# A change to a kernel

A Trainium2 kernel in raw Bass for eight cores. Each change is traced through the code before it is run; then its result is given, and at the end why.

## The inputs

From the reference program:

~~~python
kernel_name = 'mk_sandwich_d1_jaxref_1024_85deba'
def setup_inputs(seed: int = 0):
    np.random.seed(seed)
    _w = jnp.asarray
    def _L0_attn_setup():
        import jax, jax.numpy as jnp
        import numpy as np
        B, S, D = (4, 2048, 1024)
        KD, VD = (1024, 1024)
        key = jax.random.key(seed)
        ks = jax.random.split(key, 9)
        sc_in = 1.0 / np.sqrt(D)
        sc_v = 1.0 / np.sqrt(VD)
        return {'x': jax.random.normal(ks[0], (B, S, D), dtype=jnp.float32), 'Wq': jax.random.normal(ks[1], (KD, D), dtype=jnp.float32) * sc_in, 'bq': jax.random.normal(ks[2], (KD,), dtype=jnp.float32) * 0.01, 'Wk': jax.random.normal(ks[3], (KD, D), dtype=jnp.float32) * sc_in, 'bk': jax.random.normal(ks[4], (KD,), dtype=jnp.float32) * 0.01, 'Wv': jax.random.normal(ks[5], (VD, D), dtype=jnp.float32) * sc_in, 'bv': jax.random.normal(ks[6], (VD,), dtype=jnp.float32) * 0.01, 'Wo': jax.random.normal(ks[7], (D, VD), dtype=jnp.float32) * sc_v, 'bo': jax.random.normal(ks[8], (D,), dtype=jnp.float32) * 0.01}
    _L0_attn_in = _L0_attn_setup()
    def _L0_ffn_setup():
        import jax, jax.numpy as jnp
        import numpy as np
        INT4_QMAX = 7.0
        def simulate_quantize_int4(w):
            scale = jnp.max(jnp.abs(w)) / INT4_QMAX
            q = jnp.clip(jnp.round(w / scale), -8.0, 7.0)
            return q * scale
        key = jax.random.key(seed)
        k_x, k_w, k_bias, k_a, k_b = jax.random.split(key, 5)
        d_in, features, rank = (1024, 1024, 16)
        x = jax.random.normal(k_x, (4, 8192, d_in), dtype=jnp.float32)
        kernel = jax.random.normal(k_w, (d_in, features), dtype=jnp.float32)
        bias = jax.random.normal(k_bias, (features,), dtype=jnp.float32)
        a = jax.random.normal(k_a, (d_in, rank), dtype=jnp.float32) * (1.0 / np.sqrt(d_in))
        b = jax.random.normal(k_b, (rank, features), dtype=jnp.float32) * 0.01
        return {'x': x, 'kernel': kernel, 'bias': bias, 'a': a, 'b': b}
    _L0_ffn_in = _L0_ffn_setup()
    _d = {
        "L0_attn_x": _L0_attn_in["x"],
        "L0_attn_Wq": _L0_attn_in["Wq"],
        "L0_attn_bq": _L0_attn_in["bq"],
        "L0_attn_Wk": _L0_attn_in["Wk"],
        "L0_attn_bk": _L0_attn_in["bk"],
        "L0_attn_Wv": _L0_attn_in["Wv"],
        "L0_attn_bv": _L0_attn_in["bv"],
        "L0_attn_Wo": _L0_attn_in["Wo"],
        "L0_attn_bo": _L0_attn_in["bo"],
        "L0_ffn_kernel": _L0_ffn_in["kernel"],
        "L0_ffn_bias": _L0_ffn_in["bias"],
        "L0_ffn_a": _L0_ffn_in["a"],
        "L0_ffn_b": _L0_ffn_in["b"],
    }
    _x0 = _d["L0_attn_x"]
    _d["L0_attn_x"] = jax.random.normal(jax.random.fold_in(jax.random.key(seed), 1), (16, 4096, 1024), dtype=_x0.dtype)
    del _x0
    return _d
~~~

## The kernel

This version passes the check below. Parts that the changes do not touch are left out, as marked.

~~~python
import numpy as np
from contextlib import ExitStack
import concourse.bass as bass
import concourse.mybir as mybir
from concourse.bass_utils import run_bass_kernel_spmd
F32 = mybir.dt.float32
BF16 = mybir.dt.bfloat16
AF = mybir.ActivationFunctionType
ALU = mybir.AluOpType
AX = mybir.AxisListType
D = 1024
SEQ = 4096
NSEQ = 2
EPS = 1e-5
NEGBIG = -1.0e30
MAGIC = 12582912.0
AORD = [(1, g) for g in range(7, -1, -1)] + [(0, g) for g in range(7, -1, -1)]
NA = 4 * len(AORD)
def a_steps():
    out = [("WL", k, 1) for k in range(4)] + [("T", n) for n in range(4)]
    out += [("WL", k, 1) for k in range(4, 8)] + [("WL", k, 0) for k in range(8)] + [("BO",)]
    out += [("C", k, 1) for k in range(8)] + [("J", n) for n in range(4)] + [("C", k, 0) for k in range(8)]
# ... lines 23 to 67 left out
ASTEPS = a_steps()
JDONE = {_n: _i + 1 for _i, _n in enumerate(st[1] for st in ASTEPS if st[0] == "J")}
BORD = [(0, t) for t in (19, 31, 10, 30, 0, 29, 11, 28, 1, 27, 12, 26, 2, 25, 13, 24, 3, 23, 14, 22, 4, 21, 9, 20, 5, 18, 8, 17,
# ... lines 71 to 73 left out
FIRST = {}
# ... lines 75 to 77 left out
LAST = {_g: max(_i for _i, (_s, _t) in enumerate(BORD) if _s == 0 and _t >= 4 * _g) for _g in range(8)}
RELOAD = {}
# ... lines 80 to 82 left out
def pieces(i):
    n = BORD[i][1] + 1
    return [(0, n)] if n <= 12 else [(0, n // 2), (n // 2, n)]
NB = len(BORD)
NPC = [len(pieces(i)) for i in range(NB)]
CP = [sum(NPC[:i]) for i in range(NB + 1)]
NCH = [(t + 4) // 4 for _, t in BORD]
CS = [sum(NCH[:i]) for i in range(NB + 1)]
def slot_of(seq, g):
    return g if seq == 0 else 7 - g
def pair_ring():
    uses = [("u", 0)]
    for st in ASTEPS:
        if st[0] == "bo":
            uses.append(("bo", 0))
        elif st[0] in ("N", "V"):
            uses.append((st[0], st[1]))
    return uses
PUSE = pair_ring()
PNUM = {k: n for n, k in enumerate(PUSE)}
def build_nc():
    nc = bass.Bass("TRN2", target_bir_lowering=False, dynamic_dma_scratch_size=1024)
    x_in = nc.dram_tensor("x", [NSEQ, SEQ, D], F32, kind="ExternalInput").ap()
    w_h = {n: nc.dram_tensor(n, [D, D], F32, kind="ExternalInput").ap()
           for n in ("wq", "wk", "wv", "woT", "fk")}
    bc_h = {n: nc.dram_tensor(n, [128, 8], F32, kind="ExternalInput").ap() for n in ("bq", "bk", "bv")}
    bo_h = nc.dram_tensor("bo", [128, D], F32, kind="ExternalInput").ap()
    fbias_h = nc.dram_tensor("fbias", [1, D], F32, kind="ExternalInput").ap()
    fa_h = nc.dram_tensor("fa", [128, 128], F32, kind="ExternalInput").ap()
    fb_h = nc.dram_tensor("fb", [16, D], F32, kind="ExternalInput").ap()
    y_out = nc.dram_tensor("y", [NSEQ, SEQ, D], F32, kind="ExternalOutput").ap()
    g_scr = nc.dram_tensor("g_scr", [NSEQ, 32, 128, 1024], BF16, kind="Internal").ap()
    h_scr = nc.dram_tensor("h_scr", [8, 128, 4096], BF16, kind="Internal").ap()
    v_scr = nc.dram_tensor("v_scr", [8, 128, 4096], BF16, kind="Internal").ap()
    ident_f_h = nc.inline_tensor(np.eye(128, dtype=np.float32), "ident_f").ap()
# ... lines 118 to 121 left out
    with ExitStack() as ctx:
        ec = ctx.enter_context
        def sb(name, cols, dt, parts=128):
            return ec(nc.sbuf_tensor(name, [parts, cols], dt))
        def over(name, cols, dt):
            with nc.sbuf_tensor(name, [128, cols], dt) as t:
                pass
            return t
        with nc.sbuf_tensor("wqb", [128, 8192], BF16) as wqb, nc.sbuf_tensor("wkb", [128, 8192], BF16) as wkb:
            pass
        with nc.sbuf_tensor("wvb", [128, 8192], BF16) as wvb:
            pass
        with nc.sbuf_tensor("fbst", [128, 1024], F32) as fbst:
            pass
        hT = sb("hT", 8 * 4096, BF16)
        wst = over("wst", 16384, F32)
        V = sb("V", 8 * 4096, BF16)
        woTb = over("woTb", 8192, BF16)
        W = sb("W", 8192, BF16)
        with nc.sbuf_tensor("M", [128, 8192], BF16) as M:
            with nc.sbuf_tensor("hP", [128, 4096], BF16) as hP, nc.sbuf_tensor("bkB", [128, 1024], BF16) as bkB, \
                    nc.sbuf_tensor("bvB", [128, 1024], BF16) as bvB, nc.sbuf_tensor("bqb", [128, 8], BF16) as bqb:
                pass
            with nc.sbuf_tensor("N", [128, 8192], BF16) as N, nc.sbuf_tensor("Gst", [128, 4096], BF16) as Gst, \
                    nc.sbuf_tensor("u", [128, 1024], F32) as u, nc.sbuf_tensor("h", [128, 3072], BF16) as h:
                pass
        SA = sb("SA", 4096, F32)
        P = sb("P", 4096, BF16)
        PT = sb("PT", 2 * 4096, BF16)
        h2 = sb("h2", 2 * 1024, BF16)
        h2T = sb("h2T", 2 * 1024, BF16)
        ec(nc.sbuf_tensor("gap", [128, 1024], BF16))
        a_f = over("a_f", 128, F32)
        with nc.sbuf_tensor("junk", [128, 1024], BF16) as junk, nc.sbuf_tensor("boT", [128, 1024], F32) as boT:
            pass
        Gq = sb("Gq", 3 * 1024, BF16)
        xr = sb("xr", 4 * 1024, F32)
        mask = sb("mask", 128, F32)
        a_bf = sb("a_bf", 256, BF16)
        identf = over("identf", 128, F32)
        B4 = sb("B4", 1024, BF16)
        xaT = sb("xaT", 256, BF16)
        one16 = sb("one16", 1, F32)
        cq = sb("cq", 64, F32)
        st = sb("st", 4 * 64, F32)
        stA = sb("stA", 4 * 24, F32)
        g0 = sb("g0", 9, F32)
        fq = sb("fq", 32, F32)
        mhalf = sb("mhalf", 1, F32)
        onesf = sb("onesf", 128, F32, 1)
        bcol = sb("bcol", 24, F32)
        def ps(name, cols, dt):
            return ec(nc.psum_tensor(name, [128, cols], dt))
        S0, S1, S2, X0 = ps("S0", 512, F32), ps("S1", 512, F32), ps("S2", 512, F32), ps("X0", 512, F32)
        O = ps("O", 1024, F32)
        F = ps("F", 1024, F32)
        SR, PP = (S0, S1, S2), (O, F)
        MB = (S0[:], S1[:], S2[:], X0[:], O[:, 0:512], O[:, 512:1024], F[:, 0:512], F[:, 512:1024])
        def sem(name):
            return ec(nc.semaphore(name))
        cst_ld, fb_ld, bo_ld = sem("cst_ld"), sem("fb_ld"), sem("bo_ld")
        w_ld = [sem(f"w_ld{i}") for i in range(16)]
        bias_d, castq_d, castk_d, castv_d, casto_d, ones_d = (
            sem(n) for n in ("bias_d", "castq_d", "castk_d", "castv_d", "casto_d", "ones_d"))
        m_d, m_eva, m_evv, u_d, u_ev, gc_d, gc_ev, bo_d, bo_ev, n_d, n_ev = (
            sem(n) for n in ("m_d", "m_eva", "m_evv", "u_d", "u_ev", "gc_d", "gc_ev", "bo_d", "bo_ev", "n_d", "n_ev"))
        xa_ld = [sem(f"xa_ld{i}") for i in range(4)]
        a_bn, a_ag, a_ve, a_r, a_nb, h_d, c_d, c0_d = (
            sem(n) for n in ("a_bn", "a_ag", "a_ve", "a_r", "a_nb", "h_d", "c_d", "c0_d"))
        g_d, g_ev, v_d, v_ev = (sem(n) for n in ("g_d", "g_ev", "v_d", "v_ev"))
        gst_st = [sem(f"gst_st{i}") for i in range(4)]
        hs_st = [sem(f"hs_st{i}") for i in range(8)]
        vs_st = [sem(f"vs_st{i}") for i in range(8)]
        fm_d, fq_d, fs_d, fw_d, fz_d, fb4_d = (sem(n) for n in ("fm_d", "fq_d", "fs_d", "fw_d", "fz_d", "fb4_d"))
        gq_ld = [sem(f"gq_ld{i}") for i in range(3)]
        x_ld = [sem(f"x_ld{i}") for i in range(4)]
        y_st = [sem(f"y_st{i}") for i in range(4)]
        hl_ld = [sem(f"hl_ld{i}") for i in range(8)]
        vl_ld = [sem(f"vl_ld{i}") for i in range(8)]
        s_d, abs_d, mk_d, mx_d, mm_d, nm_d, exp_d, pv_d = (
            sem(n) for n in ("s_d", "abs_d", "mk_d", "mx_d", "mm_d", "nm_d", "exp_d", "pv_d"))
        ob_d, oa_d, oe_d, or_d, om_d, x1_d, xb_d, xg_d, r2_d, n2_d = (
            sem(n) for n in ("ob_d", "oa_d", "oe_d", "or_d", "om_d", "x1_d", "xb_d", "xg_d", "r2_d", "n2_d"))
        h2_d, xp_d, xa_ev, ff_d = (sem(n) for n in ("h2_d", "xp_d", "xa_ev", "ff_d"))
        hx_tr = [sem(f"hx_tr{i}") for i in range(4)]
        h2_tr = [sem(f"h2_tr{i}") for i in range(2)]
        pt_tr = [[sem(f"pt_tr{i}{p}") for p in range(2)] for i in range(2)]
        ol_d, ov_d, xv_d, fv_d, fb_d, fg_d, fr_d, fn_d, z_d, cf_d, y_d = (
            sem(n) for n in ("ol_d", "ov_d", "xv_d", "fv_d", "fb_d", "fg_d", "fr_d", "fn_d", "z_d", "cf_d", "y_d"))
        def pair_free(e, num):
            if num == 0:
                e.wait_ge(m_evv, 7)
                return
            if num == 1:
                e.wait_ge(m_eva, 8)
                e.wait_ge(m_evv, 8)
                return
            kind, i = PUSE[num - 2]
            if kind == "u":
# ... lines 221 to 225 left out
            else:
                e.wait_ge(v_ev, i + 1)
        def sA(n, lo, hi=None):
            b = (n % 4) * 24
            return stA[:, b + lo:b + (lo + 1 if hi is None else hi)]
        def sB(i, lo, hi=None):
            b = (i % 4) * 64
            return st[:, b + lo:b + (lo + 1 if hi is None else hi)]
        def xs(i):
            return xr[:, (i % 4) * 1024:(i % 4 + 1) * 1024]
        def hs(n):
            return hP[:, n * 1024:(n + 1) * 1024] if n < 4 else h[:, (n % 3) * 1024:(n % 3 + 1) * 1024]
        def a_slot(n):
            seq, g = AORD[n // 4]
            return g, 4 * g + n % 4
        block = ec(nc.Block())
        def tensor_prog(t):
            for k in range(8):
                t.wait_ge(castq_d, k + 1)
                t.wait_ge(castk_d, k + 1)
                for c in range(8):
                    mm = t.matmul(out=MB[c], lhsT=wqb[:, k * 1024 + c * 128:k * 1024 + (c + 1) * 128],
                                  rhs=wkb[:, k * 1024:k * 1024 + 512], start=(k == 0), stop=(k == 7))
                    if k == 7:
                        mm.then_inc(m_d, 1)
            for k in range(8):
                for c in range(8):
                    if k == 0:
                        t.wait_ge(m_evv if c % 2 else m_eva, c // 2 + 1)
                    mm = t.matmul(out=MB[c], lhsT=wqb[:, k * 1024 + c * 128:k * 1024 + (c + 1) * 128],
                                  rhs=wkb[:, k * 1024 + 512:k * 1024 + 1024], start=(k == 0), stop=(k == 7))
                    if k == 7:
                        mm.then_inc(m_d, 1)
            t.wait_ge(bias_d, 4)
            t.wait_ge(m_evv, 5)
# ... lines 261 to 264 left out
            for k in range(8):
                mm = t.matmul(out=S0[:, 8:9], lhsT=bkB[:, k * 128:(k + 1) * 128], rhs=bqb[:, k:k + 1],
                              start=(k == 0), stop=(k == 7))
            mm.then_inc(gc_d, 1)
            pair_free(t, 0)
            for hh in range(2):
                for k in range(8):
                    mm = t.matmul(out=O[:, hh * 512:(hh + 1) * 512], lhsT=bkB[:, k * 128:(k + 1) * 128],
                                  rhs=wqb[:, k * 1024 + hh * 512:k * 1024 + (hh + 1) * 512],
                                  start=(k == 0), stop=(k == 7))
            mm.then_inc(u_d, 1)
            for step in ASTEPS:
                tensor_a(t, *step)
# ... lines 278 to 286 left out
        def tensor_a(t, kind, a=0, c=0):
            if kind == "G":
# ... lines 289 to 299 left out
                if c == 0:
                    for k in range(4):
                        t.wait_ge(hx_tr[k], 16 * (a + 1))
                for dc in range(8):
                    mm = t.matmul(out=SR[n % 3][:], lhsT=M[:, dc * 1024 + c * 128:dc * 1024 + (c + 1) * 128],
                                  rhs=hT[:, g * 4096 + dc * 512:g * 4096 + (dc + 1) * 512],
                                  start=(dc == 0), stop=(dc == 7))
                mm.then_inc(g_d, 1)
            elif kind == "bo":
                num = PNUM["bo", 0]
                pair_free(t, num)
                t.wait_ge(casto_d, 8)
                for hh in range(2):
                    for k in range(8):
                        mm = t.matmul(out=PP[num % 2][:, hh * 512:(hh + 1) * 512], lhsT=bvB[:, k * 128:(k + 1) * 128],
                                      rhs=woTb[:, k * 1024 + hh * 512:k * 1024 + (hh + 1) * 512],
                                      start=(k == 0), stop=(k == 7))
                mm.then_inc(bo_d, 1)
            elif kind == "N":
                num = PNUM["N", a]
                pair_free(t, num)
                t.wait_ge(castv_d, 8)
                for k in range(8):
                    for hh in range(2):
                        mm = t.matmul(out=PP[num % 2][:, hh * 512:(hh + 1) * 512],
                                      lhsT=wvb[:, k * 1024 + a * 128:k * 1024 + (a + 1) * 128],
                                      rhs=woTb[:, k * 1024 + hh * 512:k * 1024 + (hh + 1) * 512],
                                      start=(k == 0), stop=(k == 7))
                mm.then_inc(n_d, 1)
            elif kind == "V":
                n = a
# ... lines 331 to 335 left out
                for dc in range(8):
                    for hh in range(2):
                        mm = t.matmul(out=PP[num % 2][:, hh * 512:(hh + 1) * 512],
                                      lhsT=hT[:, g * 4096 + dc * 512 + (n % 4) * 128:g * 4096 + dc * 512 + (n % 4 + 1) * 128],
                                      rhs=N[:, dc * 1024 + hh * 512:dc * 1024 + (hh + 1) * 512],
                                      start=(dc == 0), stop=(dc == 7))
                mm.then_inc(v_d, 1)
            elif kind == "Q":
                if a == 0:
                    t.wait_ge(fs_d, 1)
                    t.transpose(out=X0[0:1, 0:128], in_=fq[:, 8:9], identity=identf[:]).then_inc(fq_d, 1)
                else:
                    t.wait_ge(ones_d, 1)
# ... lines 349 to 351 left out
        def ffn_bank(i, hh):
            if i == NB - 3:
                return SR[hh][:]
            return (O if i == NB - 2 else F)[:, hh * 512:(hh + 1) * 512]
        def values_pair(i):
            return F if i == NB - 1 else O
        def pt_use(i, p):
            return sum(NPC[j] > p for j in range(i % 2, i, 2))
        def scores(t, i):
            seq, tile = BORD[i]
            t.wait_ge(gq_ld[i % 3], 16 * (i // 3 + 1))
            for c in range(NCH[i]):
# ... lines 364 to 366 left out
                if j < 3:
                    t.wait_ge(g_ev, 126 + j)
                else:
                    t.wait_ge(abs_d, j - 2)
                if seq and FIRST[seq, c] == i:
                    t.wait_ge(hl_ld[sl], 16)
                for dc in range(8):
                    mm = t.matmul(out=SR[(j + 2) % 3][:, 0:wd], lhsT=Gq[:, (i % 3) * 1024 + dc * 128:(i % 3) * 1024 + (dc + 1) * 128],
                                  rhs=hT[:, sl * 4096 + dc * 512:sl * 4096 + dc * 512 + wd],
                                  start=(dc == 0), stop=(dc == 7))
                mm.then_inc(s_d, 1)
        def values(t, i):
            seq, tile = BORD[i]
            if i == NB - 1:
                t.wait_ge(z_d, NB - 3)
            elif i:
                t.wait_ge(x1_d, i)
            else:
                t.wait_ge(v_ev, NA)
            for h0, h1 in ((0, 1), (1, 2)) if i == NB - 1 else ((0, 2),):
                for blk in range(tile + 1):
                    for p, (lo, hi) in enumerate(pieces(i)):
                        if blk == lo:
                            t.wait_ge(pt_tr[i % 2][p], 16 * (pt_use(i, p) + 1))
                    sl = slot_of(seq, blk // 4)
                    if seq and blk % 4 == 0 and FIRST[seq, blk // 4] == i:
                        t.wait_ge(vl_ld[sl], 16)
                    for hh in range(h0, h1):
                        mm = t.matmul(out=values_pair(i)[:, hh * 512:(hh + 1) * 512],
                                      lhsT=PT[:, (i % 2) * 4096 + blk * 128:(i % 2) * 4096 + (blk + 1) * 128],
                                      rhs=V[:, sl * 4096 + (blk % 4) * 1024 + hh * 512:sl * 4096 + (blk % 4) * 1024 + (hh + 1) * 512],
                                      start=(blk == 0), stop=(blk == tile))
                mm.then_inc(pv_d, 1)
        def ffn(t, i):
            o = (i % 2) * 1024
            t.wait_ge(h2_tr[i % 2], 16 * (i // 2 + 1))
            if i:
                t.wait_ge(xa_ev, i)
            for dc in range(8):
                q = 32 * (dc % 4)
                mm = t.matmul(out=X0[q:q + 32, 0:128], lhsT=a_bf[:, dc * 32:(dc + 1) * 32],
                              rhs=h2T[:, o + dc * 128:o + (dc + 1) * 128], start=(dc < 4), stop=(dc >= 4),
                              tile_position=(0, q))
            mm.then_inc(xp_d, 1)
            if i == NB - 3:
                t.wait_ge(abs_d, CS[NB])
            elif i > NB - 3:
                t.wait_ge(x1_d, i + 1)
            elif i:
                t.wait_ge(z_d, i)
            else:
                t.wait_ge(v_ev, NA)
                t.wait_ge(fw_d, 8)
                t.wait_ge(fb4_d, 1)
            for h0, h1 in ((0, 1), (1, 2)) if i == NB - 1 else ((0, 2),):
                for dc in range(8):
                    for hh in range(h0, h1):
                        t.matmul(out=ffn_bank(i, hh), lhsT=h2T[:, o + dc * 128:o + (dc + 1) * 128],
                                 rhs=W[:, dc * 1024 + hh * 512:dc * 1024 + (hh + 1) * 512], start=(dc == 0), stop=False)
                t.wait_ge(xa_ev, i + 1)
                for hh in range(h0, h1):
                    mm = t.matmul(out=ffn_bank(i, hh), lhsT=xaT[:, (i % 2) * 128:(i % 2 + 1) * 128],
                                  rhs=B4[:, hh * 512:(hh + 1) * 512], start=False, stop=True)
                mm.then_inc(ff_d, 1)
        def vector_prog(v):
            v.memset(a_bf[:], 0.0).then_inc(bias_d, 1)
# ... lines 433 to 437 left out
            for n in range(4):
                stats(v, n)
            v.wait_ge(cst_ld, 16 * 7)
            v.wait_ge(bias_d, 1)
            v.tensor_copy(out=a_bf.ap().rearrange("p (dc r) -> p dc r", r=32)[:, :, 0:16],
                          in_=a_f.ap().rearrange("p (dc r) -> p dc r", r=16)).then_inc(bias_d, 1)
            v.tensor_copy(out=bqb[:], in_=bcol[:, 0:8]).then_inc(bias_d, 1)
            for dst, c0 in ((bkB, 8), (bvB, 16)):
# ... lines 446 to 449 left out
            v.wait_ge(gc_d, 1)
            v.tensor_scalar_mul(out=g0[:], in0=S0[:, 0:9], scalar1=1.0 / 32.0).then_inc(gc_ev, 1)
            v.wait_ge(u_d, 1)
            v.tensor_scalar_mul(out=u[:], in0=O[:], scalar1=1.0 / 32.0).then_inc(u_ev, 1)
            for step in ASTEPS:
                vector_a(v, *step)
            for i in range(-1, NB):
                first = i + 1 >= NB or BORD[i + 1][1] < 2
                early = first or NCH[i + 1] <= 3
                here = i >= 2 and i < NB - 1
                if 0 <= i - 1:
                    attn_stats(v, i - 1)
                    if first and here:
                        xa_evac(v, i - 2)
                    attn_out(v, i - 1)
                    if early and not first and here:
                        xa_evac(v, i - 2)
                    attn_out2(v, i - 1)
                if i + 1 < NB:
                    row_max(v, i + 1, i - 2 if here and not early else None)
                if here:
                    ffn_out(v, i - 2)
            attn_stats(v, NB - 1)
            xa_evac(v, NB - 3)
            attn_out(v, NB - 1)
            attn_out2(v, NB - 1)
            xa_evac(v, NB - 2)
            ffn_out(v, NB - 3)
            ffn_stats(v, NB - 2)
            xa_evac(v, NB - 1)
            ffn_sum(v, NB - 2)
            ffn_stats(v, NB - 1)
            ffn_sum(v, NB - 1)
        def m_evac_v(v, hh):
            for c in (0, 4, 5, 6) if hh else (1, 3, 5, 7):
                v.wait_ge(m_d, 8 * hh + c + 1)
                v.tensor_scalar_mul(out=M[:, c * 1024 + hh * 512:c * 1024 + (hh + 1) * 512], in0=MB[c],
                                    scalar1=1.0 / 32.0).then_inc(m_evv, 1)
        def stats(v, n):
            xt = xs(n)
            v.wait_ge(xa_ld[n % 4], 16 * (n // 4 + 1))
            if n >= 4:
                v.wait_ge(h_d, n - 3)
            v.bn_stats(out=sA(n, 0, 6), in_=xt[:, 0:512])
            v.bn_stats(out=sA(n, 6, 12), in_=xt[:, 512:1024]).then_inc(a_bn, 1)
            v.wait_ge(a_bn, n + 1)
            v.bn_aggr(out=sA(n, 12, 14), in_=sA(n, 0, 12)).then_inc(a_ag, 1)
        def vector_a(v, kind, a=0, c=0):
            if kind == "L":
                stats(v, a)
            elif kind == "C" and c == 0 and a % 2:
                merge_cast(v, a, c)
            elif kind == "J":
# ... lines 503 to 507 left out
                if JDONE[n] > 1:
                    v.wait_ge(c_d, JDONE[n] - 1)
                    v.wait_ge(c0_d, JDONE[n] - 1)
                else:
                    v.wait_ge(bias_d, 4)
                v.scalar_tensor_tensor(out=junk[:], in0=hs(n), scalar=1.0, in1=u[:],
# ... lines 514 to 542 left out
            elif kind == "Q" and a == 0:
                v.wait_ge(fq_d, 1)
                v.tensor_reduce(out=fq[0:1, 9:10], in_=X0[0:1, 0:128], axis=AX.X, op=ALU.max).then_inc(fs_d, 1)
                v.wait_ge(fs_d, 2)
                v.reciprocal(out=fq[0:1, 10:11], in_=fq[0:1, 9:10]).then_inc(fs_d, 1)
# ... lines 548 to 552 left out
            elif kind == "Q":
                v.wait_ge(fq_d, 2)
                v.tensor_copy(out=fq[:, 16:18], in_=X0[:, 128:130]).then_inc(fs_d, 1)
                v.wait_ge(fs_d, 6)
            elif kind == "ZB":
# ... lines 558 to 565 left out
        def row_max(v, i, xa):
            seq, tile = BORD[i]
            for c in range(NCH[i]):
                wd = min(512, 128 * (tile + 1) - 512 * c)
                if c == NCH[i] - 1 and xa is not None:
                    xa_evac(v, xa)
                v.wait_ge(abs_d, CS[i] + c + 1)
                if c == NCH[i] - 1:
                    dg = SA[:, tile * 128:(tile + 1) * 128]
                    v.tensor_add(out=dg, in0=dg, in1=mask[:]).then_inc(mk_d, 1)
                    v.wait_ge(mk_d, i + 1)
                v.reduce_max(out=sB(i, 54 + c), in_=SA[:, c * 512:c * 512 + wd], axis=AX.X).then_inc(mx_d, 1)
            v.wait_ge(mx_d, CS[i + 1])
            if NCH[i] > 1:
                v.reduce_max(out=sB(i, 53), in_=sB(i, 54, 54 + NCH[i]), axis=AX.X).then_inc(mm_d, 1)
                src = sB(i, 53)
            else:
                v.tensor_copy(out=sB(i, 53), in_=sB(i, 54)).then_inc(mm_d, 1)
                src = sB(i, 53)
            v.wait_ge(mm_d, i + 1)
            v.tensor_scalar_mul(out=sB(i, 62), in0=src, scalar1=-1.0).then_inc(nm_d, 1)
        def xa_evac(v, i):
            v.wait_ge(xp_d, i + 1)
            if i >= 2:
                v.wait_ge(ff_d, i - 1)
            v.tensor_scalar_add(out=xaT[:, (i % 2) * 128:(i % 2 + 1) * 128], in0=X0[:, 0:128],
                                scalar1=one16[:]).then_inc(xa_ev, 1)
        def attn_stats(v, i):
            v.wait_ge(pv_d, i + 1)
            v.bn_stats(out=sB(i, 0, 6), in_=values_pair(i)[:, 0:512])
            if i == NB - 1:
                v.wait_ge(pv_d, NB + 1)
            v.bn_stats(out=sB(i, 6, 12), in_=values_pair(i)[:, 512:1024]).then_inc(ob_d, 1)
            v.wait_ge(ob_d, i + 1)
            v.bn_aggr(out=sB(i, 12, 14), in_=sB(i, 0, 12)).then_inc(oa_d, 1)
        def attn_out(v, i):
            v.wait_ge(x_ld[i % 4], 16 * (i // 4 + 1))
            v.wait_ge(or_d, i + 1)
            v.scalar_tensor_tensor(out=xs(i), in0=values_pair(i)[:], scalar=sB(i, 15), in1=xs(i), op0=ALU.mult,
                                   op1=ALU.add).then_inc(x1_d, 1)
        def attn_out2(v, i):
            v.wait_ge(x1_d, i + 1)
            v.bn_stats(out=sB(i, 20, 26), in_=xs(i)[:, 0:512])
            v.bn_stats(out=sB(i, 26, 32), in_=xs(i)[:, 512:1024]).then_inc(xb_d, 1)
            v.wait_ge(xb_d, i + 1)
            v.bn_aggr(out=sB(i, 32, 34), in_=sB(i, 20, 32)).then_inc(xg_d, 1)
        def ffn_stats(v, i):
            v.wait_ge(ff_d, i + 1)
            v.bn_stats(out=sB(i, 36, 42), in_=ffn_bank(i, 0))
            if i == NB - 1:
                v.wait_ge(ff_d, NB + 1)
            v.bn_stats(out=sB(i, 42, 48), in_=ffn_bank(i, 1)).then_inc(fb_d, 1)
            v.wait_ge(fb_d, i + 1)
            v.bn_aggr(out=sB(i, 48, 50), in_=sB(i, 36, 48)).then_inc(fg_d, 1)
        def ffn_sum(v, i):
            v.wait_ge(fr_d, i + 1)
            if i not in (NB - 3, NB - 1):
                v.scalar_tensor_tensor(out=xs(i), in0=(O if i == NB - 2 else F)[:], scalar=sB(i, 50), in1=xs(i), op0=ALU.mult,
                                       op1=ALU.add).then_inc(z_d, 1)
                return
            for hh in range(2):
                xh = xs(i)[:, hh * 512:(hh + 1) * 512]
                r = v.scalar_tensor_tensor(out=xh, in0=ffn_bank(i, hh), scalar=sB(i, 50), in1=xh, op0=ALU.mult, op1=ALU.add)
                if hh or i == NB - 1:
                    r.then_inc(z_d, 1)
        def ffn_out(v, i):
            ffn_stats(v, i)
            ffn_sum(v, i)
        def scalar_prog(s):
            for dst, src in ((mask, mask_h), (a_f, fa_h), (one16, one16_h), (identf, ident_f_h)):
                s.dma_start(out=dst[:], in_=src).then_inc(cst_ld, 16)
            for i, n in enumerate(("bq", "bk", "bv")):
                s.dma_start(out=bcol[:, 8 * i:8 * i + 8], in_=bc_h[n]).then_inc(cst_ld, 16)
            for k in range(8):
                s.wait_ge(w_ld[2 * k + 1], 16)
                s.activation(out=wkb[:, k * 1024:(k + 1) * 1024], in_=wst[:, (2 * k + 1) * 1024:(2 * k + 2) * 1024],
                             func=AF.Identity, scale=1.0).then_inc(castk_d, 1)
            m_evac_s(s, 0)
            for n in range(4):
                ln1(s, n)
            m_evac_s(s, 1)
            for step in ASTEPS:
                scalar_a(s, *step)
            for i in range(-1, NB + 1):
                if 0 <= i + 1 < NB:
                    for c in range(min(5, NCH[i + 1])):
                        scores_abs(s, i + 1, c)
                        if c == min(2, NCH[i + 1]) - 1 and i >= 3:
                            finish_y(s, i - 3)
                        if c == 0 and i in RELOAD:
                            reload(s, *RELOAD[i])
                elif i == NB - 1:
                    finish_y(s, i - 3)
                if 0 <= i - 1 < NB:
                    s.wait_ge(n2_d, i)
                    if i - 1 >= 2:
                        s.wait_ge(h2_tr[(i - 1) % 2], 16 * ((i - 1) // 2))
                    s.activation(out=h2[:, ((i - 1) % 2) * 1024:((i - 1) % 2 + 1) * 1024], in_=xs(i - 1), func=AF.Identity,
                                 bias=sB(i - 1, 35), scale=sB(i - 1, 34)).then_inc(h2_d, 1)
                if 0 <= i + 1 < NB:
                    for c in range(5, NCH[i + 1]):
                        scores_abs(s, i + 1, c)
                    softmax(s, i + 1)
            finish_y(s, NB - 3)
            finish_y(s, NB - 2)
            s.wait_ge(cf_d, NB)
            for hh in range(2):
                xh = xs(NB - 1)[:, hh * 512:(hh + 1) * 512]
                s.wait_ge(z_d, NB + hh)
                s.activation(out=xh, in_=xh, func=AF.Identity, bias=sB(NB - 1, 52), scale=1.0).then_inc(y_d, 1)
        def finish_y(s, i):
            s.wait_ge(z_d, i + 1)
            s.wait_ge(cf_d, i + 1)
            s.activation(out=xs(i), in_=xs(i), func=AF.Identity, bias=sB(i, 52), scale=1.0).then_inc(y_d, 1)
            seq, tile = BORD[i]
            s.wait_ge(y_d, i + 1)
            s.dma_start(out=y_out[seq, tile * 128:(tile + 1) * 128, :], in_=xs(i)).then_inc(y_st[i % 4], 16)
        def reload(s, sl, values):
            s.wait_ge(pv_d, LAST[sl] + 1)
            if values:
                s.wait_ge(vs_st[7 - sl], 16)
                s.dma_start(out=V[:, sl * 4096:(sl + 1) * 4096], in_=v_scr[7 - sl]).then_inc(vl_ld[sl], 16)
            else:
                s.wait_ge(hs_st[7 - sl], 16)
                s.dma_start(out=hT[:, sl * 4096:(sl + 1) * 4096], in_=h_scr[7 - sl]).then_inc(hl_ld[sl], 16)
        def m_evac_s(s, hh):
            for c in (1, 2, 3, 7) if hh else (0, 2, 4, 6):
                s.wait_ge(m_d, 8 * hh + c + 1)
                s.activation(out=M[:, c * 1024 + hh * 512:c * 1024 + (hh + 1) * 512], in_=MB[c], func=AF.Identity,
                             scale=1.0 / 32.0).then_inc(m_eva, 1)
        def ln1(s, n):
            s.wait_ge(a_nb, n + 1)
            if n >= 7:
                s.wait_ge(hx_tr[(n - 3) % 4], 16 * ((n - 3) // 4 + 1))
                s.wait_ge(c_d, JDONE[n - 3])
            s.activation(out=hs(n), in_=xs(n),
                         func=AF.Identity, bias=sA(n, 15), scale=sA(n, 14)).then_inc(h_d, 1)
        def scalar_a(s, kind, a=0, c=0):
            if kind == "H":
                ln1(s, a)
            elif kind == "C" and c == 1 and a < 4:
                s.wait_ge(w_ld[2 * a + 1], 32)
                s.activation(out=woTb[:, a * 1024:(a + 1) * 1024], in_=wst[:, (2 * a + 1) * 1024:(2 * a + 2) * 1024],
                             func=AF.Identity, scale=1.0).then_inc(casto_d, 1)
            elif kind == "G":
                n = 8 * a + c
# ... lines 712 to 716 left out
                s.activation(out=dst, in_=SR[n % 3].ap().rearrange("p (tl j) -> p tl j", tl=4), func=AF.Identity,
                             bias=g0[:, c:c + 1], scale=1.0).then_inc(g_ev, 1)
                if c % 2:
                    seq, g = AORD[a]
# ... lines 721 to 729 left out
            elif kind == "N":
                s.wait_ge(n_d, a + 1)
                if a == 0:
                    s.wait_ge(c_d, max(JDONE[n] for n in range(4)))
                    for k in range(4):
                        s.wait_ge(hx_tr[k], 16)
                s.activation(out=N[:, a * 1024:(a + 1) * 1024], in_=PP[PNUM["N", a] % 2][:], func=AF.Identity,
                             scale=1.0).then_inc(n_ev, 1)
        def scores_abs(s, i, c):
            seq, tile = BORD[i]
            j = CS[i] + c
            wd = min(512, 128 * (tile + 1) - 512 * c)
            s.wait_ge(s_d, j + 1)
            if c == 0:
                if i:
                    s.wait_ge(exp_d, CP[i])
                else:
                    s.wait_ge(c0_d, NA)
            s.activation(out=SA[:, c * 512:c * 512 + wd], in_=SR[(j + 2) % 3][:, 0:wd], func=AF.Abs,
                         bias=cq[:, seq * 32 + tile:seq * 32 + tile + 1], scale=1.0).then_inc(abs_d, 1)
        def softmax(s, i):
            s.wait_ge(nm_d, i + 1)
            for p, (lo, hi) in enumerate(pieces(i)):
                if p == 0 and i:
                    for q in range(NPC[i - 1]):
                        s.wait_ge(pt_tr[(i - 1) % 2][q], 16 * (pt_use(i - 1, q) + 1))
                s.activation(out=P[:, lo * 128:hi * 128], in_=SA[:, lo * 128:hi * 128], func=AF.Exp, bias=sB(i, 62),
                             scale=1.0, accum_out=sB(i, (63, 17)[p])).then_inc(exp_d, 1)
        def sync_prog(sp):
            for k in range(8):
                for j, wn in enumerate(("wq", "wk")):
                    sp.dma_start(out=wst[:, (2 * k + j) * 1024:(2 * k + j + 1) * 1024],
                                 in_=w_h[wn][k * 128:(k + 1) * 128, :]).then_inc(w_ld[2 * k + j], 16)
            for n in range(4):
                xa_load(sp, n)
            for step in ASTEPS:
                sync_a(sp, *step)
            for k in range(4):
                sp.wait_ge(gst_st[k], 16 * max(stored(0), stored(1)))
            sp.wait_ge(c_d, NA)
            g_load(sp, 0)
            sp.wait_ge(h_d, NA)
            for i in range(4):
                x_load(sp, i)
            sp.wait_ge(v_ev, NA)
            g_load(sp, 1)
            for k in range(4):
                sp.wait_ge(gst_st[k], 16 * 16)
            g_load(sp, 2)
            for i in range(-1, NB + 2):
                if 0 <= i - 1 < NB:
                    j = i - 1
                    sp.wait_ge(h2_d, j + 1)
                    if j >= 2:
                        sp.wait_ge(ff_d, j - 1)
                    sp.dma_start(out=h2T[:, (j % 2) * 1024:(j % 2 + 1) * 1024].rearrange("p (c j) -> p c j", c=8),
                                 in_=h2[:, (j % 2) * 1024:(j % 2 + 1) * 1024], transpose=True).then_inc(h2_tr[j % 2], 16)
                if 0 <= i + 1 < NB:
                    j = i + 1
                    if j + 3 < NB:
                        sp.wait_ge(s_d, CS[j + 1])
                        g_load(sp, j + 3)
                    if j >= 2:
                        sp.wait_ge(pv_d, j - 1)
                    if j == 0:
                        sp.wait_ge(v_ev, NA)
                    for p, (lo, hi) in enumerate(pieces(j)):
                        sp.wait_ge(exp_d, CP[j] + p + 1)
                        o = (j % 2) * 4096
                        sp.dma_start(out=PT[:, o + lo * 128:o + hi * 128].rearrange("p (c j) -> p c j", j=128),
                                     in_=P[:, lo * 128:hi * 128], transpose=True).then_inc(pt_tr[j % 2][p], 16)
                if 0 <= i - 3 and i + 1 < NB:
# ... lines 802 to 804 left out
            for hh in range(2):
                sp.wait_ge(y_d, NB + hh)
                sp.dma_start(out=y_out[seq, tile * 128:(tile + 1) * 128, hh * 512:(hh + 1) * 512],
                             in_=xs(NB - 1)[:, hh * 512:(hh + 1) * 512]).then_inc(y_st[3], 16)
            for k in range(4):
                sp.wait_ge(y_st[k], 16 * (NB // 4 + (k == 3)))
        def xa_load(sp, n):
            seq, g = AORD[n // 4]
            tt = 4 * g + n % 4
            if n >= 4:
                sp.wait_ge(h_d, n - 3)
            sp.dma_start(out=xs(n), in_=x_in[seq, tt * 128:(tt + 1) * 128, :]).then_inc(xa_ld[n % 4], 16)
        def merge_load(sp, k, j):
            if j == 0:
                sp.wait_ge(castq_d, k + 1)
            else:
                sp.wait_ge(castk_d, k + 1)
            sp.dma_start(out=wst[:, (2 * k + j) * 1024:(2 * k + j + 1) * 1024],
                         in_=w_h["woT" if j else "wv"][k * 128:(k + 1) * 128, :]).then_inc(w_ld[2 * k + j], 16)
        def merge_cast(e, k, j):
            e.wait_ge(w_ld[2 * k + j], 32)
            if j == 0:
                e.wait_ge(u_d, 1)
            e.tensor_copy(out=(woTb if j else wvb)[:, k * 1024:(k + 1) * 1024],
                          in_=wst[:, (2 * k + j) * 1024:(2 * k + j + 1) * 1024]).then_inc(casto_d if j else castv_d, 1)
        def x_load(sp, i):
            seq, tile = BORD[i]
            sp.dma_start(out=xs(i), in_=x_in[seq, tile * 128:(tile + 1) * 128, :]).then_inc(x_ld[i % 4], 16)
        def stored(i):
            seq, tile = BORD[i]
            return AORD.index((seq, tile // 4)) + 1
        def g_load(sp, i):
            seq, tile = BORD[i]
            sp.dma_start(out=Gq[:, (i % 3) * 1024:(i % 3 + 1) * 1024], in_=g_scr[seq, tile]).then_inc(gq_ld[i % 3], 16)
        def sync_a(sp, kind, a=0, c=0):
            if kind == "T":
# ... lines 841 to 853 left out
                if n >= 4:
                    sp.wait_ge(hx_tr[n % 4], 16 * (n // 4))
                sp.dma_start(out=dst, in_=hs(n), transpose=True).then_inc(hx_tr[n % 4], 16)
            elif kind == "X":
                xa_load(sp, a)
# ... lines 859 to 862 left out
            elif kind == "HS":
                g = AORD[a][1]
                for k in range(4):
                    sp.wait_ge(hx_tr[k], 16 * (a + 1))
                sp.dma_start(out=h_scr[g], in_=hT[:, g * 4096:(g + 1) * 4096]).then_inc(hs_st[g], 16)
            elif kind == "FK":
# ... lines 869 to 895 left out
        def ln1_scale(g, n):
            g.wait_ge(a_ag, n + 1)
            if n >= 4:
                g.wait_ge(h_d, n - 3)
            g.tensor_scalar_add(out=sA(n, 17), in0=sA(n, 13), scalar1=EPS).then_inc(a_ve, 1)
            g.wait_ge(a_ve, n + 1)
            g.tensor_tensor(out=sA(n, 14), in0=sA(n, 17), in1=mhalf[:], op=ALU.pow).then_inc(a_r, 1)
            g.wait_ge(a_r, n + 1)
            g.tensor_scalar(out=sA(n, 15), in0=sA(n, 12), scalar1=sA(n, 14), scalar2=-1.0, op0=ALU.mult,
                            op1=ALU.mult).then_inc(a_nb, 1)
        def attn_scale(g, i):
# ... lines 907 to 927 left out
            g.tensor_scalar(out=sB(i, 35), in0=sB(i, 32), scalar1=sB(i, 34), scalar2=-1.0, op0=ALU.mult,
                            op1=ALU.mult).then_inc(n2_d, 1)
        def ffn_scale(g, i):
            g.wait_ge(fg_d, i + 1)
            g.tensor_add(out=sB(i, 53), in0=sB(i, 49), in1=fq[:, 17:18]).then_inc(fv_d, 1)
            g.wait_ge(fv_d, i + 1)
            g.tensor_tensor(out=sB(i, 50), in0=sB(i, 53), in1=mhalf[:], op=ALU.pow).then_inc(fr_d, 1)
            g.wait_ge(fr_d, i + 1)
            g.tensor_scalar(out=sB(i, 51), in0=sB(i, 48), scalar1=sB(i, 50), scalar2=-1.0, op0=ALU.mult,
                            op1=ALU.mult).then_inc(fn_d, 1)
            g.wait_ge(fn_d, i + 1)
            g.tensor_add(out=sB(i, 52), in0=sB(i, 51), in1=sB(i, 16)).then_inc(cf_d, 1)
# ... lines 940 to 945 left out
_CACHE = {}
def lay_out(inputs):
    def f32(name):
        return np.ascontiguousarray(np.asarray(inputs[name], dtype=np.float32))
    def cols(name):
        return np.ascontiguousarray(f32(name).reshape(8, 128).T)
# ... lines 952 to 978 left out
~~~

## The check

Each version is built for the chip and then run in the instruction-level simulator with its race detector on. The run must end, and the outputs must be finite and agree with the reference within bounds. A version can fail by a data race, a semaphore race, a deadlock, NaN or inf, wrong values, a read of memory that it has not written, or a refusal by the build. The simulator fills memory that was never written with NaN and refuses most reads of bytes that still belong to an earlier tile.

## Change 1, to the kernel above

~~~diff
--- before.py
+++ after.py
@@ -150,6 +150,8 @@
         PT = sb("PT", 2 * 4096, BF16)
         h2 = sb("h2", 2 * 1024, BF16)
         h2T = sb("h2T", 2 * 1024, BF16)
+        with nc.sbuf_tensor("identf2", [128, 128], F32) as identf2, nc.sbuf_tensor("identb2", [128, 128], BF16) as identb2:
+            pass
         ec(nc.sbuf_tensor("gap", [128, 1024], BF16))
         a_f = over("a_f", 128, F32)
         with nc.sbuf_tensor("junk", [128, 1024], BF16) as junk, nc.sbuf_tensor("boT", [128, 1024], F32) as boT:
@@ -172,7 +174,10 @@
         bcol = sb("bcol", 24, F32)
         def ps(name, cols, dt):
             return ec(nc.psum_tensor(name, [128, cols], dt))
-        S0, S1, S2, X0 = ps("S0", 512, F32), ps("S1", 512, F32), ps("S2", 512, F32), ps("X0", 512, F32)
+        S0, S1 = ps("S0", 512, F32), ps("S1", 512, F32)
+        with nc.psum_tensor("T1", [128, 1024], BF16) as T1, nc.psum_tensor("T0", [128, 1024], BF16) as T0:
+            pass
+        S2, X0 = ps("S2", 512, F32), ps("X0", 512, F32)
         O = ps("O", 1024, F32)
         F = ps("F", 1024, F32)
         SR, PP = (S0, S1, S2), (O, F)
@@ -186,6 +191,7 @@
         m_d, m_eva, m_evv, u_d, u_ev, gc_d, gc_ev, bo_d, bo_ev, n_d, n_ev = (
             sem(n) for n in ("m_d", "m_eva", "m_evv", "u_d", "u_ev", "gc_d", "gc_ev", "bo_d", "bo_ev", "n_d", "n_ev"))
         xa_ld = [sem(f"xa_ld{i}") for i in range(4)]
+        tp_d, tp_eva, tp_evv, idb_d = sem("tp_d"), sem("tp_eva"), sem("tp_evv"), sem("idb_d")
         a_bn, a_ag, a_ve, a_r, a_nb, h_d, c_d, c0_d = (
             sem(n) for n in ("a_bn", "a_ag", "a_ve", "a_r", "a_nb", "h_d", "c_d", "c0_d"))
         g_d, g_ev, v_d, v_ev = (sem(n) for n in ("g_d", "g_ev", "v_d", "v_ev"))
@@ -397,9 +403,28 @@
                                       rhs=V[:, sl * 4096 + (blk % 4) * 1024 + hh * 512:sl * 4096 + (blk % 4) * 1024 + (hh + 1) * 512],
                                       start=(blk == 0), stop=(blk == tile))
                 mm.then_inc(pv_d, 1)
+        def last_h2_transposed(t):
+            t.wait_ge(abs_d, CS[NB])
+            t.wait_ge(idb_d, 1)
+            for dc in range(8):
+                if dc % 4 == 0:
+                    t.wait_ge(h2_d, NB + dc // 4)
+                    t.wait_ge(xa_ev, NB - 1)
+                mm = t.transpose(out=(T0 if dc // 4 else T1)[:, (dc % 4) * 128:(dc % 4 + 1) * 128], in_=h2[:, ((NB - 1) % 2) * 1024 + dc * 128:
+                                                                          ((NB - 1) % 2) * 1024 + (dc + 1) * 128], identity=identb2[:])
+                if dc % 4 == 3:
+                    mm.then_inc(tp_d, 1)
+        def last_h2_half(h):
+            o = ((NB - 1) % 2) * 1024 + 512 * h
+            return h2T[:, o:o + 512], (T0 if h else T1)[:, 0:512]
         def ffn(t, i):
             o = (i % 2) * 1024
-            t.wait_ge(h2_tr[i % 2], 16 * (i // 2 + 1))
+            if i == NB - 1:
+                last_h2_transposed(t)
+                t.wait_ge(tp_eva, 1)
+                t.wait_ge(tp_evv, 1)
+            else:
+                t.wait_ge(h2_tr[i % 2], 16 * (i // 2 + 1))
             if i:
                 t.wait_ge(xa_ev, i)
             for dc in range(8):
@@ -474,11 +499,15 @@
             attn_out(v, NB - 1)
             attn_out2(v, NB - 1)
             xa_evac(v, NB - 2)
-            ffn_out(v, NB - 3)
+            ffn_stats(v, NB - 3)
+            v.wait_ge(tp_d, 2)
+            v.wait_ge(ff_d, NB - 2)
+            dst, src = last_h2_half(1)
+            v.tensor_copy(out=dst, in_=src).then_inc(tp_evv, 1)
+            ffn_sum(v, NB - 3)
+            xa_evac(v, NB - 1)
             ffn_stats(v, NB - 2)
-            xa_evac(v, NB - 1)
-            ffn_sum(v, NB - 2)
-            ffn_stats(v, NB - 1)
+            ffn_stats(v, NB - 1, NB - 2)
             ffn_sum(v, NB - 1)
         def m_evac_v(v, hh):
             for c in (0, 4, 5, 6) if hh else (1, 3, 5, 7):
@@ -609,10 +638,11 @@
             v.bn_stats(out=sB(i, 26, 32), in_=xs(i)[:, 512:1024]).then_inc(xb_d, 1)
             v.wait_ge(xb_d, i + 1)
             v.bn_aggr(out=sB(i, 32, 34), in_=sB(i, 20, 32)).then_inc(xg_d, 1)
-        def ffn_stats(v, i):
+        def ffn_stats(v, i, between=None):
             v.wait_ge(ff_d, i + 1)
             v.bn_stats(out=sB(i, 36, 42), in_=ffn_bank(i, 0))
             if i == NB - 1:
+                ffn_sum(v, between)
                 v.wait_ge(ff_d, NB + 1)
             v.bn_stats(out=sB(i, 42, 48), in_=ffn_bank(i, 1)).then_inc(fb_d, 1)
             v.wait_ge(fb_d, i + 1)
@@ -656,7 +686,21 @@
                             reload(s, *RELOAD[i])
                 elif i == NB - 1:
                     finish_y(s, i - 3)
-                if 0 <= i - 1 < NB:
+                if i == 4:
+                    s.wait_ge(cst_ld, 16 * 8)
+                    s.activation(out=identb2[:], in_=identf2[:], func=AF.Identity, scale=1.0).then_inc(idb_d, 1)
+                if i - 1 == NB - 1:
+                    s.wait_ge(n2_d, NB)
+                    s.wait_ge(h2_tr[(NB - 1) % 2], 16 * ((NB - 1) // 2))
+                    for h in range(2):
+                        o = ((NB - 1) % 2) * 1024 + 512 * h
+                        s.activation(out=h2[:, o:o + 512], in_=xs(NB - 1)[:, 512 * h:512 * h + 512], func=AF.Identity,
+                                     bias=sB(NB - 1, 35), scale=sB(NB - 1, 34)).then_inc(h2_d, 1)
+                    s.wait_ge(tp_d, 1)
+                    s.wait_ge(ff_d, NB - 2)
+                    dst, src = last_h2_half(0)
+                    s.activation(out=dst, in_=src, func=AF.Identity, scale=1.0).then_inc(tp_eva, 1)
+                elif 0 <= i - 1 < NB:
                     s.wait_ge(n2_d, i)
                     if i - 1 >= 2:
                         s.wait_ge(h2_tr[(i - 1) % 2], 16 * ((i - 1) // 2))
@@ -771,13 +815,16 @@
             sp.wait_ge(h_d, NA)
             for i in range(4):
                 x_load(sp, i)
+            for k in range(4):
+                sp.wait_ge(hx_tr[k], 16 * (NA // 4))
+            sp.dma_start(out=identf2[:], in_=ident_f_h).then_inc(cst_ld, 16)
             sp.wait_ge(v_ev, NA)
             g_load(sp, 1)
             for k in range(4):
                 sp.wait_ge(gst_st[k], 16 * 16)
             g_load(sp, 2)
             for i in range(-1, NB + 2):
-                if 0 <= i - 1 < NB:
+                if 0 <= i - 1 < NB - 1:
                     j = i - 1
                     sp.wait_ge(h2_d, j + 1)
                     if j >= 2:
~~~

### Trace

1. The hunks, in order.
- SBUF: `identf2` [128,128] F32 and `identb2` [128,128] BF16, released at once, so they lie on the first 768 bytes of `gap`.
- PSUM: `T1` and `T0`, BF16 [128,1024], one bank each, released before `S2, X0`. So `T1` aliases `S2` and `T0` aliases `X0`.
- New semaphores `tp_d`, `tp_eva`, `tp_evv`, `idb_d`.
- TensorE: `last_h2_transposed` does 8 transposes of `h2` into `T1`/`T0`, called in `ffn` for i = NB-1 in place of the `h2_tr` wait.
- VectorE tail reordered, with a copy `T0` to `h2T`.
- `ffn_stats` gains `between`, so `ffn_sum(NB-2)` moves inside it.
- ScalarE: identity cast at i == 4; last `h2` written in two halves; copy `T1` to `h2T`.
- SP: load of `identf2` on `cst_ld`; the last `h2` DMA transpose is dropped.

2. Space and operands. The new tensors reuse bytes of `gap`, `S2` and `X0`, so neither total grows. Each transpose takes BF16 data and a BF16 identity from SBUF and writes BF16 to PSUM. The Trainium skill, "PSUM — Partial Sum Buffer", says a transpose writes its input dtype uncast, and that 2-byte elements land correctly for unit-step, even, word-aligned runs. 128 elements at byte offsets 0, 256, 512, 768 qualify. Both evacuations only read PSUM as BF16 and write SBUF.

3. Writers of the new names. `identf2`: the SP DMA, read after `s.wait_ge(cst_ld, 16 * 8)`. `identb2`: that activation, read after `t.wait_ge(idb_d, 1)`. `T1[:, 0:512]`: dc 0..3, read after `tp_d >= 1`. `T0[:, 0:512]`: dc 4..7, read after `tp_d >= 2`. Each read covers exactly the written columns.

4. What else lies under `identf2`? `M` starts where `SA` starts. Bytes from there: `M` 16384, `N` to 32768, `Gst` to 40960, `u` to 45056, `h` to 51200. The later layout: `SA` 16384, `P` to 24576, `PT` to 40960, `h2` to 45056, `h2T` to 49152. So `identf2` is 49152..49664 and `identb2` 49664..49920, both inside `h` slot 2 (49152..51200), used by n = 5, 8, ..., 62. ScalarE writes to `h` are covered by `sp.wait_ge(h_d, NA)`. The transposing reads are covered by `hx_tr[k] >= 16 * 16`: each semaphore gets 16 DMAs out of 64.

5. Does the VectorE read of `hs(62)` in step J (`in0=hs(n)`) finish before the DMA overwrites it? SP has `sp.wait_ge(c_d, NA)` earlier. `ln1` uses `s.wait_ge(c_d, JDONE[n - 3])` before overwriting an `h` slot, so `c_d` counts finished J reads, and 64 covers all of them. The `identb2` write follows through `cst_ld >= 128`, which inherits those SP waits.

6. `cst_ld` now takes an eighth increment. VectorE waits `cst_ld >= 112` for seven ScalarE-issued DMAs. Can the eighth fill that count? It is issued after `hx_tr` at 256 and `c_d` at 64. The J steps sit on VectorE after `v.wait_ge(cst_ld, 16 * 7)`, so the new increment comes after that wait. 128 needs all eight DMAs. Other waits on `cst_ld` may lie in `gpsimd_prog`, which is left out.

7. Can ScalarE stall at i == 4? SP reaches the new DMA before its main loop, needing only phase-A counts, so `cst_ld` reaches 128 independently of phase B.

8. `h2_d` counts: NB-1 increments for tiles 0..NB-2, then NB and NB+1 for the halves, matching `NB + dc // 4`. SP waits at most `h2_d >= NB-1`. The write keeps its `n2_d` and `h2_tr` waits. With NB even, parity 1 needs DMAs for j = 1, 3, ..., NB-3, which number (NB-2)/2 = (NB-1)//2, all still issued.

9. Bank `S2`/`T1`. Last earlier readers are `scores_abs`, closed by `t.wait_ge(abs_d, CS[NB])`. `ffn_bank(NB-3, hh)` is `SR[0]`, `SR[1]`, not `S2`. ScalarE reads `T1` while TensorE writes `T0`, a different bank.

10. Bank `X0`/`T0`. The earlier reader `xa_evac(NB-2)` raises `xa_ev` to NB-1, which the transposes wait for. The later `X0` matmuls for NB-1 follow `t.wait_ge(tp_evv, 1)`, attached to the copy out of `T0`. Do the written-bits survive? dc 0..3 carry `start=True`, one per quadrant, and dc 4..7 add on bits set by those matmuls, so the transposes leave no trace.

11. `h2T` half at parity (NB-1)%2. Its earlier readers are the matmuls of `ffn(NB-3)`. Both new writers wait `ff_d >= NB-2`, the increment on the last matmul of that call, and the Trainium skill, "TensorE: Matmul & The Clock Gate", says matmuls complete in program order. The DMA write for NB-3 precedes those matmuls via `h2_tr`. The readers in `ffn(NB-1)` wait on `tp_eva` and `tp_evv`. Layout: chunk dc at `o + dc*128`, as the DMA produced.

12. Cycle in the tail? The order of calls in `tensor_prog` is left out; `ff_d` counts imply NB-3, NB-2, NB-1.
- `ffn(NB-2)` needs `xa_ev >= NB-1` and `x1_d >= NB-1`, both given before VectorE waits on `tp_d >= 2`. Its `h2_tr` comes from SP.
- The transposes need `h2_d`. ScalarE first runs `finish_y(NB-4)`, needing `z_d >= NB-3` from `ffn_out(NB-4)` in the VectorE loop, then `n2_d >= NB`.
- `n2_d >= NB` needs `attn_scale(NB-1)`, fed by `attn_out2(NB-1)`. GpSimd's order is left out. `ffn_scale(NB-3)` could not come first: it needs `ffn_stats(NB-3)`, which on VectorE stands behind `attn_out(v, NB - 1)` and its `or_d` wait. `ffn_scale(NB-2)` could not come first in the passing code unless it were fed earlier; that order is unseen.
- `ffn(NB-1)` after `tp_evv`: `x1_d >= NB` is met, and `xa_ev >= NB` comes from `xa_evac(NB-1)` after `ffn_sum(NB-3)`, whose `fr_d >= NB-2` needs only `fg_d`.

13. Tail counts. `z_d`: NB-3 gives NB-2, NB-2 gives NB-1, the halves give NB and NB+1, as before. `fb_d`, `fg_d` keep order NB-3, NB-2, NB-1. `ffn_sum(NB-2)` reads `O` and `xs(NB-2)` between two `bn_stats` writing `sB(NB-1)`, with no shared bytes. VectorE reads `F[:, 0:512]` while TensorE writes the other bank. `F` is free for `ffn(NB-1)` by `x1_d >= NB`.

14. Weighing. No fault was followed to a failure. The riskiest new access is the DMA into `identf2` over `h` slot 2, closed by `sp.wait_ge(c_d, NA)`, `sp.wait_ge(h_d, NA)` and the new `hx_tr` waits. Residual risk lies in the unseen GpSimd order and other `cst_ld` waits. The forecast is a pass.

Verdict before the run: it passes the check (chance of passing: 77 in 100).

### Result

The version passed the check. It also gave the right result on a Trainium2 chip.

## Why change 1 passed

A near version failed with a data race:

~~~text
PsumBankConflict: PSUM bank conflict (core 0): Activation READ(T1) and the earlier PE WRITE(T1) both use PSUM bank 2, partitions 0-31, and nothing orders them: the earlier instruction is PE instruction #8472 and engine Activation is only synchronized with PE instructions through #8468.
Prior Instruction I-9620 :  PE Matmult out=[dt.bfloat16@T1_set+896:[[1024, 128], [1, 128]]] in=[dt.bfloat16@identb2_set:[[128, 128], [1, 128]], dt.bfloat16@h2_set+1920:[[2048, 128], [1, 128]]] start_tensor_calc=True stop_tensor_calc=True is_transpose=True tile_size=(128, 128) tile_position=(0, 0)  update:S[tp_d]++1
[cut]
~~~

From that version to this one:

~~~diff
--- before.py
+++ after.py
@@ -176,5 +176,5 @@
             return ec(nc.psum_tensor(name, [128, cols], dt))
         S0, S1 = ps("S0", 512, F32), ps("S1", 512, F32)
-        with nc.psum_tensor("T1", [128, 1024], BF16) as T1:
+        with nc.psum_tensor("T1", [128, 1024], BF16) as T1, nc.psum_tensor("T0", [128, 1024], BF16) as T0:
             pass
         S2, X0 = ps("S2", 512, F32), ps("X0", 512, F32)
@@ -410,5 +410,6 @@
                 if dc % 4 == 0:
                     t.wait_ge(h2_d, NB + dc // 4)
-                mm = t.transpose(out=T1[:, dc * 128:(dc + 1) * 128], in_=h2[:, ((NB - 1) % 2) * 1024 + dc * 128:
+                    t.wait_ge(xa_ev, NB - 1)
+                mm = t.transpose(out=(T0 if dc // 4 else T1)[:, (dc % 4) * 128:(dc % 4 + 1) * 128], in_=h2[:, ((NB - 1) % 2) * 1024 + dc * 128:
                                                                           ((NB - 1) % 2) * 1024 + (dc + 1) * 128], identity=identb2[:])
                 if dc % 4 == 3:
@@ -416,5 +417,5 @@
         def last_h2_half(h):
             o = ((NB - 1) % 2) * 1024 + 512 * h
-            return h2T[:, o:o + 512], T1[:, 512 * h:512 * h + 512]
+            return h2T[:, o:o + 512], (T0 if h else T1)[:, 0:512]
         def ffn(t, i):
             o = (i % 2) * 1024
~~~

The most fragile place is the PSUM staging of the last `h2` transposes. The rule comes from the Trainium skill, "PSUM — Partial Sum Buffer": two engines must not touch one bank and quadrant at once, even at disjoint columns. The message applies the same rule.

In the near version all eight transposes wrote `T1[:, dc * 128:(dc + 1) * 128]`, one 2 KiB bank. ScalarE's copy waits for the transposes only through `s.wait_ge(tp_d, 1)`, raised at dc 3, so its read of columns 0..511 was unordered against dc 4..7. The message names that pair: Activation READ(T1) against I-9620, the write at `T1_set+896` (dc 7, 7 × 128) from `h2_set+1920` (1024 + 896), in bank 2. ScalarE was synchronized only through #8468, four instructions before #8472.

This version sends dc 4..7 to `T0` through `(T0 if dc // 4 else T1)`. `T1` then takes no write after `tp_d` reaches 1, and VectorE reads `T0` only after `v.wait_ge(tp_d, 2)`. `T0` aliases `X0`, so two more lines hold it. `t.wait_ge(xa_ev, NB - 1)` puts the transposes after `xa_evac(v, NB - 2)` has read `X0`. If `ffn(NB-2)` comes before `ffn(NB-1)`, as the `ff_d` counts imply, its own `t.wait_ge(xa_ev, i + 1)` already gives that order, and a version without the new line was not run. `t.wait_ge(tp_evv, 1)` puts the next `X0` matmuls after the copy out of `T0`. The chip run also gave the right result.

The trace in hindsight. Steps 9 and 10 decided it: "ScalarE reads `T1` while TensorE writes `T0`, a different bank", and the `xa_ev` and `tp_evv` waits around `X0`. Step 14 ranked the `identf2` DMA as riskiest; the near version's fault lay in the bank of step 9. Step 5 inferred what `c_d` counts from `ln1`, since the J increment is left out. Step 6 left `gpsimd_prog`'s waits on `cst_ld` open, step 8 assumed NB even, and step 12 rested on the unseen call orders. The pass settles these doubts for the check: no semaphore race and no deadlock.

To carry over. When PE output in PSUM is evacuated in parts while later matmuls or transposes still run, check that each part read sits in a bank the PE no longer writes, since disjoint columns of one bank and quadrant still collide. If the extra bank aliases a live tensor, check the waits on its last reader and before its next writer.
